# A change to a kernel

A Trainium2 kernel in raw Bass. Each change is traced through the code before it is run; then its result is given, and at the end why.

## The inputs

From the reference program:

~~~python
kernel_name = 'mk_seq_preln_d2_jaxref_r8_a4e663'
~~~

The reference program's inputs, by name, type and shape:

~~~text
L0_attn_x: float32 [4, 512, 512]
L0_attn_attn_qkvw: float32 [512, 1536]
L0_attn_attn_qkvb: float32 [1536]
L0_attn_attn_ow: float32 [512, 512]
L0_attn_attn_ob: float32 [512]
L0_ffn_q_scales: float32 [512, 16]
L0_ffn_q_vals: int32 [512, 16, 32]
L0_ffn_bias: float32 [512]
L1_attn_wq: float32 [512, 512]
L1_attn_wk: float32 [512, 512]
L1_attn_wv: float32 [512, 512]
L1_attn_wo: float32 [512, 512]
L1_ffn_k0: bool [512, 512]
L1_ffn_s0: float32 []
L1_ffn_k1: bool [512, 512]
L1_ffn_s1: float32 []
L1_ffn_k2: bool [512, 512]
L1_ffn_s2: float32 []
~~~

## The kernel

This version passes the check below. Parts that the changes do not touch are left out, as marked.

~~~python
from contextlib import ExitStack
import numpy as np
import concourse.bass as bass
from concourse import mybir
B, T, C = 4, 512, 512
HEADS = 32
HD = C // HEADS
P = 128
KT = C // P
QT = T // P
TILES = B * QT
GROUPS = B * KT
GH = P // HD
QH = 4
PARTS = 3
NEG = -1e30
SCALE = HD ** -0.5
EPS = 1e-5
EXC = round(C * 0.8)
INH = 0.8 / (1.0 - 0.8)
BLOCKS = ((0, 3), (3, 2), (5, 1))
QK_ROWS = HD * 6
MAX_ROWS = QK_ROWS + PARTS
ALU = mybir.AluOpType
ACT = mybir.ActivationFunctionType
F32 = mybir.dt.float32
F32R = mybir.dt.float32r
BF16 = mybir.dt.bfloat16
# ... lines 29 to 44 stand in the diff
    c[:, NSIN:NSIN + QT] = -np.sin(pos)
    w = np.where(np.arange(C) < EXC, 1.0, -INH).astype(np.float32).reshape(KT, P).T
    c[:, SGN_MUL:SGN_MUL + KT] = 2.0 * w
    c[:, SGN_ADD:SGN_ADD + KT] = -w
    return c
def wait(eng, sem, value):
    if not (isinstance(value, int) and value <= 0):
        eng.wait_ge(sem, value)
def gated_wait(dve, gate, sem, value):
    dve.wait_ge(sem, value)
    dve.memset(gate[:, :], 0.0)
class Memory:
    def __init__(self, nc, ctx, tag, side="left"):
        self.nc, self.ctx, self.tag, self.side, self.sems = nc, ctx, tag, side, []
    def sb(self, name, shape, dt=F32):
        return self.ctx.enter_context(self.nc.sbuf_tensor(f"{self.tag}_{name}", shape, dt, side=self.side))
    def bank(self, name):
        return self.ctx.enter_context(self.nc.psum_tensor(f"{self.tag}_{name}", [P, 512], F32))
    def sem(self, name):
        s = self.ctx.enter_context(self.nc.semaphore(f"{self.tag}_{name}"))
        self.sems.append(s)
        return s
    def clear_sems(self):
        with self.nc.Block() as block:
            @block.sync
            def _(sp):
                for s in self.sems:
                    sp.sem_clear(s)
def three_pass(pe, out, lhs_hi, lhs_lo, rhs_hi, rhs_lo, first, last):
    pe.matmul(out, lhs_hi, rhs_hi, start=first, stop=False)
    pe.matmul(out, lhs_hi, rhs_lo, start=False, stop=False)
    return pe.matmul(out, lhs_lo, rhs_hi, start=False, stop=last)
def over_batches(eng, tile):
    for qt in range(QT):
        tile(0, qt, True, True)
    with eng.Fori(1, B - 1) as b:
        for qt in range(QT):
            tile(b, qt, True, True)
    for qt in range(QT):
        tile(B - 1, qt, qt < QT - 1, qt < QT - 2)
def before(b, kt):
    return (b, kt - 1) if kt else (b - 1, QT - 1)
class QkvWeights:
    def __init__(self, nc, stack, layer, side):
        m = Memory(nc, stack, f"qkv{layer}", side)
        self.hi = m.sb("w_hi", [P, 3, KT, C], F32R)
        self.lo = m.sb("w_lo", [P, 3, KT, C], F32R)
def pre_phase(nc, layer, io, X, V, parts_dram, parts_out, const, weights):
    rope = layer == 1
    W3 = 3 * C
    w_hi, w_lo = weights.hi, weights.lo
    with ExitStack() as ctx:
        m = Memory(nc, ctx, f"pre{layer}")
        if not rope:
            w_raw = m.sb("w_raw", [P, 2, KT, C])
            bias = m.sb("bias", [P, W3])
        eps = m.sb("eps", [P, 1])
        gate = m.sb("gate", [P, 1])
        xn = m.sb("xn", [P, 2, C])
        xT_hi = m.sb("xT_hi", [P, 2, C], F32R)
        xT_lo = m.sb("xT_lo", [P, 2, C], F32R)
        stats = m.sb("stats", [P, 2, 6])
        mean_var = m.sb("mean_var", [P, 2, 2])
        std = m.sb("std", [P, 2, 1])
        rstd = m.sb("rstd", [P, 2, 1])
        qk = m.sb("qk", [P, 2, 2, C])
        turned = m.sb("turned", [P, 2, C])
        rest = m.sb("rest", [P, 2, C])
        parts = m.sb("parts", [P, 2, 2, PARTS, KT, 2 * P], BF16)
        xT_bank = m.bank("xT")
        out_bank = [m.bank(n) for n in ("q", "k", "v")]
        qkT_bank = [m.bank("qT"), m.bank("kT")]
        w_in = [m.sem(f"w_in{i}") for i in range(2)]
        bias_in, x_in = m.sem("bias_in"), m.sem("x_in")
        eps_set, w_hi_done, w_lo_done = m.sem("eps_set"), m.sem("w_hi_done"), m.sem("w_lo_done")
        ln_step, std_done, xn_done = m.sem("ln_step"), m.sem("std_done"), m.sem("xn_done")
        xT_done, xh_done, xl_done = m.sem("xT_done"), m.sem("xh_done"), m.sem("xl_done")
        mm_done = [m.sem(f"mm_{n}") for n in "qkv"]
        turn_done = [m.sem(f"turn_{n}") for n in "qk"]
        ev_done = [m.sem(f"evac_{n}") for n in "qkv"]
# ... lines 125 to 135 left out
        with nc.Block() as block:
            @block.sync
            def _(sp):
                if not rope:
# ... lines 140 to 148 left out
                    sp.dma_start(const[:, :], io["consts"]).then_inc(const_in, 16)
# ... lines 150 to 156 left out
                with sp.Fori(0, B) as b:
                    for pair in range(2):
                        for n in range(2):
                            sp.wait_ge(l_done[n], 4 * b + 2 * pair + 2)
                            for part in range(PARTS):
                                dst = parts_dram[bass.ds(4 * b, KT), n, part, :, pair * 256:pair * 256 + 256]
                                sp.dma_start(dst.rearrange("g p t -> p g t"), parts[:, pair, n, part, :, :])\
# ... lines 164 to 167 left out
            def _(act):
# ... lines 169 to 175 left out
                def turn(j, kt, n):
                    if rope:
                        act.wait_ge(mm_done[n], j + 1)
                        act.activation(turned[:, n, :], out_bank[n][:, :], ACT.Copy,
                                       scale=const[:, COS + kt:COS + kt + 1]).then_inc(turn_done[n], 1)
# ... lines 181 to 193 left out
                def tile(b, kt, xt, ln):
# ... lines 195 to 198 left out
                    if not (isinstance(j, int) and j == 0):
# ... lines 200 to 224 left out
            def _(dve):
                dve.memset(eps[:, :], EPS).then_inc(eps_set, 1)
                def ln(j, par):
# ... lines 228 to 236 left out
                    dve.tensor_scalar(xn[:, par, :], xtile(j), mean_var[:, par, 0:1], rstd[:, par, 0:1],
                                      ALU.subtract, ALU.mult).then_inc(xn_done, 1)
# ... lines 239 to 242 left out
                def evacuate(b, kt, n):
# ... lines 244 to 246 left out
                    if n == 2:
                        dve.tensor_tensor(vslice(b, kt), out_bank[2][:, :].rearrange("p (g c) -> p g c", g=KT),
                                          bias[:, 2 * C:3 * C].rearrange("p (g c) -> p g c", g=KT), ALU.add)\
                           .then_inc(ev_done[2], 1)
                    elif not rope:
                        dve.tensor_tensor(qk[:, n, par, :], out_bank[n][:, :], bias[:, n * C:(n + 1) * C], ALU.add)\
                           .then_inc(ev_done[n], 1)
                    else:
# ... lines 255 to 258 left out
                        dve.scalar_tensor_tensor(o[:, 0, :], x[:, 1, :], const[:, NSIN + kt:NSIN + kt + 1],
                                                 t[:, 0, :], ALU.mult, ALU.add)
                        dve.scalar_tensor_tensor(o[:, 1, :], x[:, 0, :], const[:, SIN + kt:SIN + kt + 1],
                                                 t[:, 1, :], ALU.mult, ALU.add).then_inc(ev_done[n], 1)
# ... lines 263 to 272 left out
                def tile(b, kt, next_x, next_ln):
# ... lines 274 to 277 left out
                    if not (isinstance(j, int) and j == 0):
# ... lines 279 to 291 left out
                            dve.tensor_tensor(w_lo[:, n, k, :], w_raw[:, n % 2, k, :], w_hi[:, n, k, :], ALU.subtract)\
                               .then_inc(w_lo_done, 1)
                        if n == 1:
                            ln(1, 1)
                else:
                    ln(1, 1)
                if not rope:
                    dve.wait_ge(const_in, 16)
                    dve.wait_ge(bias_in, 16)
                over_batches(dve, tile)
                split(B - 1, QT - 1, 1)
            @block.tensor
            def _(pe):
                ident = const[:, IDENT:IDENT + P]
                def x_transpose(j, par):
                    pe.wait_ge(xn_done, j + 1)
                    wait(pe, xl_done, j)
                    for k in range(KT):
                        t = pe.transpose(xT_bank[:, k * P:(k + 1) * P], xn[:, par, k * P:(k + 1) * P], ident)
                    t.then_inc(xT_done, 1)
                def project(j, par, n):
                    wait(pe, ev_done[n], j)
                    for k in range(KT):
                        if not rope and isinstance(j, int) and j == 0:
                            pe.wait_ge(w_lo_done, KT * n + k + 1)
                        mm = three_pass(pe, out_bank[n][:, :], xT_hi[:, par, k * P:(k + 1) * P],
                                        xT_lo[:, par, k * P:(k + 1) * P], w_hi[:, n, k, :],
                                        w_lo[:, n, k, :], k == 0, k == KT - 1)
                    mm.then_inc(mm_done[n], 1)
                def qk_transpose(j, par, n):
                    pe.wait_ge(ev_done[n], j + 1)
                    wait(pe, r_done[n], j)
                    for g in range(KT):
                        t = pe.transpose(qkT_bank[n][:, g * P:(g + 1) * P], qk[:, n, par, g * P:(g + 1) * P], ident)
                    t.then_inc(qkT_done[n], 1)
                def tile(b, kt, next_x, _):
                    j, par = 4 * b + kt, kt % 2
                    first = isinstance(j, int) and j == 0
                    pe.wait_ge(xl_done, j + 1)
                    project(j, par, 0)
                    if next_x:
                        x_transpose(j + 1, 1 - par)
                    if not first:
                        qk_transpose(j - 1, 1 - par, 1)
                    project(j, par, 1)
                    project(j, par, 2)
                    qk_transpose(j, par, 0)
                if not rope:
                    pe.wait_ge(const_in, 16)
                x_transpose(0, 0)
                over_batches(pe, tile)
                qk_transpose(TILES - 1, (TILES - 1) % 2, 1)
        m.clear_sems()
def split_by_pool(pool, hi, lo, raw, step, n):
    pool.tensor_scalar(hi, raw, 1.0, None, ALU.mult).then_inc(step, 1)
    pool.wait_ge(step, n + 1)
    pool.tensor_tensor(lo, raw, hi, ALU.subtract).then_inc(step, 1)
    pool.wait_ge(step, n + 2)
def token_tile(heads, b, qt):
    return heads[:, bass.ds(b * (QT * C), QT * C)].rearrange("p (g q c) -> p g q c", g=KT, q=QT)[:, :, qt, :]
class Post0Weights:
    def __init__(self, nc, stack):
        m = Memory(nc, stack, "post0w")
        self.hi = m.sb("w_hi", [P, 2, KT, C], F32R)
        self.lo = m.sb("w_lo", [P, 2, KT, C], F32R)
        self.bias = m.sb("bias", [P, 2, C])
        self.a_tile = m.sb("a_tile", [P, 2, C])
    def stage(self, m):
        self.raw = m.sb("w_raw", [P, 2, KT, C])
        self.codes = m.sb("codes", [P, KT, C], I32)
        self.scales = m.sb("scales", [P, KT, C])
        self.w_in = [m.sem(f"w_in{i}") for i in range(3)]
        self.step, self.bias_added = m.sem("w_step"), m.sem("bias_added")
    def load(self, sp, io):
        sp.dma_start(self.raw[:, 0, :, :], io["L0_attn_attn_ow"].rearrange("(k p) n -> p k n", p=P)).then_inc(self.w_in[0], 16)
        sp.dma_start(self.codes[:, :, :], io["L0_ffn_q_vals"].rearrange("(k p) n -> p k n", p=P)).then_inc(self.w_in[1], 16)
        for k in range(KT):
            for s in range(4):
                sp.dma_start(self.scales[32 * s:32 * s + 32, k, :],
                             io["L0_ffn_q_scales"][4 * k + s:4 * k + s + 1, :].to_broadcast([32, C]))\
# ... lines 372 to 390 stand in the diff
        pool.tensor_tensor(x, x, self.bias[:, 0, :], ALU.add)
class Post1Weights:
    def __init__(self, nc, stack):
        m = Memory(nc, stack, "post1w")
        self.hi = m.sb("w_hi", [P, KT, C], F32R)
        self.lo = m.sb("w_lo", [P, KT, C], F32R)
        self.signs = m.sb("signs", [P, 3, KT, C], F32R)
        self.s_in = m.sb("s_in", [P, 3])
        self.s2x = m.sb("s2x", [P, 3])
        self.a_tile = m.sb("a_tile", [P, 2, C])
    def stage(self, m):
        self.raw = m.sb("w_raw", [P, KT, C])
        self.bits = m.sb("bits", [P, 3, KT, C], U8)
        self.w_in = [m.sem(f"w_in{i}") for i in range(2)]
        self.step = m.sem("w_step")
    def load(self, sp, io):
        sp.dma_start(self.raw[:, :, :], io["L1_attn_wo"].rearrange("(k p) n -> p k n", p=P)).then_inc(self.w_in[0], 16)
        for n in range(3):
# ... lines 409 to 425 stand in the diff
    SPAN = 1 if causal else 2
    with ExitStack() as stack:
        m = Memory(nc, stack, f"att{layer}", "right")
        q_rows = m.sb("q_rows", [P, 4, QH, T], BF16)
        k_rows = m.sb("k_rows", [P, 4, QH, T], BF16)
        v_group = m.sb("v_group", [P, 2, QT, GH, 2 * HD])
        probs = m.sb("probs", [P, 2, QH, T])
        row_max = m.sb("row_max", [P, 2, QT, QH])
        max_rest = m.sb("max_rest", [P, QT, QH])
        zeros = m.sb("zeros", [P, QT, QH])
        max_parts = m.sb("max_parts", [P, QT, PARTS, QH], BF16)
        max_rows = m.sb("max_rows", [PARTS * QH, 2, T], BF16)
# ... lines 438 to 444 stand in the diff
        else:
            s_banks = stack.enter_context(nc.psum_tensor(f"att{layer}_s", [P, QT, 512], F32))
            s_bank = [s_banks[:, qt, :] for qt in range(QT)]
        S_ORDER = (0, 2, 1, 3) if causal else (0, 1, 2, 3)
        def with_bank(i):
            return max(i + 1, 2) if causal else i - i % SPAN + SPAN
        ST_BANKS = 3 if causal else 2
        st_bank = [m.bank(f"st{i}") for i in range(ST_BANKS)]
        o_bank = m.bank("o")
        t_bank = m.bank("t")
        t_half = t_bank[:, :].bitcast(BF16)
        consts_set, ones_set = m.sem("consts_set"), m.sem("ones_set")
        qk_in = [m.sem(f"qk_in{i}") for i in range(4)]
        s_tile, s_max = m.sem("s_tile"), m.sem("s_max")
# ... lines 459 to 465 stand in the diff
        def st_use(s, h):
            slot = 4 * (s % 2) + h
            last = max(i for i in range(slot - 8, slot) if i % 8 % ST_BANKS == slot % ST_BANKS)
            return st_bank[slot % ST_BANKS], slot - last
        def loads(t, par):
            return 8 * QK_DMAS * (t - par) + 16 * QK_DMAS
        post.stage(m)
        a_in = m.sem("a_in")
        with nc.Block() as block:
            def over_groups(eng, group, head, tail):
                for t in range(head):
                    group(t, t % 2)
                pairs = (GROUPS - head - tail) // 2
                with eng.Fori(0, pairs) as i:
                    group(2 * i + head, head % 2)
                    group(2 * i + head + 1, (head + 1) % 2)
                for t in range(head + 2 * pairs, GROUPS):
                    group(t, t % 2)
            @block.sync
            def _(sp):
                def load(t, par, quad):
                    buf = 2 * par + quad
                    for k_part, (at, count) in enumerate(BLOCKS):
                        for rows, n in ((q_rows, 0), (k_rows, 1)):
                            for i in range(count):
                                src = parts_dram[bass.ds(t, 1), n, k_part if n else i, quad * 64:quad * 64 + 64, :]
                                sp.dma_start(rows[(at + i) * HD:(at + i + 1) * HD, buf, :, :],
                                             src.rearrange("o (h d) t -> d (o h) t", d=HD)).then_inc(qk_in[buf], 16)
                def place_max(v, par, quad):
                    sp.wait_ge(max_copied, v + 1)
                    for part in range(PARTS):
                        sp.dma_start(q_rows[QK_ROWS + part:QK_ROWS + part + 1, 2 * par + quad, :, :],
                                     max_rows[part * QH:(part + 1) * QH, quad, :]).then_inc(max_in[quad], 16)
                def group(t, par):
                    static = isinstance(t, int)
                    place_max(2 * t + 1, par, 1)
                    if not static or t + 2 < GROUPS:
                        sp.wait_ge(st_tile, 16 * (2 * t + 1))
                        load(t + 2, par, 0)
                    if not static or t + 1 < GROUPS:
                        place_max(2 * t + 2, 1 - par, 0)
                    if not static or t + 2 < GROUPS:
                        sp.wait_ge(st_tile, 16 * (2 * t + 2))
                        load(t + 2, par, 1)
                for t in range(2):
                    for quad in range(2):
                        load(t, t, quad)
                for pair in range(2):
                    sp.wait_ge(parts_out[pair], B * 96)
                place_max(0, 0, 0)
                post.load(sp, io)
                over_groups(sp, group, 1, 3)
                sp.wait_ge(ctx_done, 2 * KT)
                for qt in range(2):
                    sp.dma_start(post.a_tile[:, qt, :].rearrange("p (g c) -> p g c", g=KT),
                                 token_tile(heads, 0, qt)).then_inc(a_in, 16)
                sp.wait_ge(a_in, 32)
            @block.gpsimd
            def _(pool):
                for par in range(2):
                    pool.memset(v_group[:, par, :, :, :], 1.0).then_inc(ones_set, 1)
                for buf in range(4):
                    pool.wait_ge(ones_set, 2 + buf)
                    pool.memset(k_rows[QK_ROWS:MAX_ROWS, buf, :, :], -1.0).then_inc(ones_set, 1)
                pool.wait_ge(ones_set, 6)
                pool.memset(zeros[:, :, :], 0.0).then_inc(ones_set, 1)
                pool.wait_ge(ones_set, 7)
                def max_split(v, quad):
                    pool.wait_ge(s_max, 16 * (v + 1))
                    wait(pool, maxT_done, v)
                    pool.tensor_tensor(max_parts[:, :, 0, :], row_max[:, quad, :, :], zeros[:, :, :], ALU.add)\
                        .then_inc(part_step, 1)
                    pool.wait_ge(part_step, 3 * v + 1)
                    pool.tensor_tensor(max_rest[:, :, :], row_max[:, quad, :, :], max_parts[:, :, 0, :], ALU.subtract)\
                        .then_inc(part_step, 1)
                    pool.wait_ge(part_step, 3 * v + 2)
                    pool.tensor_tensor(max_parts[:, :, 1, :], max_rest[:, :, :], zeros[:, :, :], ALU.add)\
                        .then_inc(part_step, 1)
                    pool.wait_ge(part_step, 3 * v + 3)
                    pool.tensor_tensor(max_parts[:, :, 2, :], max_rest[:, :, :], max_parts[:, :, 1, :], ALU.subtract)\
                        .then_inc(parts_ready, 1)
                def group(t, par):
                    wait(pool, pv_done, STEPS * (t - 1))
                    src = heads[:, bass.ds(t * C, C)].rearrange("p (k h d) -> p k h d", k=QT, h=GH)
# ... lines 550 to 570 stand in the diff
                        dve.wait_ge(s_tile, 16 * v + 4 * h + with_bank(i))
                        src = s_bank[qt] if causal else s_banks[:, qt:qt + SPAN, :]
                        dve.reduce_max(row_max[:, quad, qt:qt + SPAN, h:h + 1], src, AX_X)\
                           .then_inc(s_max, SPAN)
                def normalize(v, t, quad):
                    dve.wait_ge(oT_done, v + 1)
                    o = t_bank[:, :].rearrange("p (q h d) -> p q h d", q=QT, h=QH)
                    dve.reciprocal(sums[:, :, :], o[:, :, :, HD]).then_inc(sums_done, 1)
                    dve.wait_ge(sums_done, v + 1)
                    dst = heads[:, bass.ds(t * C, C)].rearrange("p (q c) -> p q c", q=QT)
                    dst = dst[:, :, quad * 64:quad * 64 + 64].rearrange("p q (h d) -> p q h d", h=QH)
                    inv = sums[:, :, :].unsqueeze(3).to_broadcast([P, QT, QH, HD])
                    dve.tensor_tensor(dst, o[:, :, :, 0:HD], inv, ALU.mult).then_inc(ctx_done, 1)
                def group(t, par):
                    static = isinstance(t, int)
                    for s in range(STEPS):
                        if not static or t + 1 < GROUPS:
                            head_max(2 * t + 2 + s // QH, s // QH, s % QH)
                        if s == 2 and not (static and t == 0):
                            normalize(2 * t - 1, t - 1, 1)
                        if s == 6:
                            normalize(2 * t, t, 0)
                for s in range(STEPS):
                    head_max(s // QH, s // QH, s % QH)
                over_groups(dve, group, 1, 1)
                normalize(2 * GROUPS - 1, GROUPS - 1, 1)
            @block.scalar
            def _(act):
                def copy_max(v, quad):
                    act.wait_ge(maxT_done, v + 1)
                    act.activation(max_rows[:, quad, :], t_half[0:PARTS * QH, 0:T], ACT.Copy).then_inc(max_copied, 1)
                def copy_out(v, step):
                    act.wait_ge(pv_done, step + 1)
                    act.activation(o_rows[:, :], o_bank[:, :], ACT.Copy).then_inc(o_copied, 1)
                def group(t, par):
                    first = isinstance(t, int) and t == 0
                    last = isinstance(t, int) and t + 1 == GROUPS
                    for s in range(STEPS):
                        k = s % QT
                        q0 = k * P if causal else 0
                        for h in range(QH):
                            act.wait_ge(st_tile, 4 * STEPS * t + 4 * s + h + 1)
                            act.activation(probs[:, s % 2, h, q0:T], st_use(s, h)[0][:, q0:T], ACT.Exp, scale=SCALE)\
                               .then_inc(exp_done, 1)
                            if s == 1 and h == 0 and not first:
                                copy_out(2 * t - 1, STEPS * t - 1)
                            if s == 2 and h == 0:
                                copy_max(2 * t + 1, 1)
                            if s == 5 and h == 0:
                                copy_out(2 * t, STEPS * t + 3)
                            if s == 6 and h == 0 and not last:
                                copy_max(2 * t + 2, 0)
                copy_max(0, 0)
                over_groups(act, group, 1, 1)
                copy_out(2 * GROUPS - 1, STEPS * GROUPS - 1)
            @block.tensor
            def _(pe):
                pe.wait_ge(consts_set, 2)
                def score_tile(v, buf, h, i):
                    qt = S_ORDER[i]
                    n = (qt + 1) * P if causal else T
                    wait(pe, s_max, 16 * v + 4 * h - QT + with_bank(i))
# ... lines 633 to 639 stand in the diff
                    q0 = k * P if causal else 0
# ... lines 641 to 649 stand in the diff
                    q0 = k * P if causal else 0
                    step = STEPS * t + s
# ... lines 652 to 658 stand in the diff
                    mm.then_inc(pv_done, 1)
                def max_transpose(v):
                    pe.wait_ge(parts_ready, v + 1)
                    wait(pe, max_copied, v)
                    wait(pe, ctx_done, v - 2)
                    for qt in range(QT):
                        t = pe.transpose(t_half[0:PARTS * QH, qt * P:(qt + 1) * P],
                                         max_parts[:, qt, :, :], identb[:, :])
                    t.then_inc(maxT_done, 1)
                def out_transpose(v, maxima):
                    pe.wait_ge(o_copied, v + 1)
                    pe.wait_ge(max_copied, maxima)
                    wait(pe, ctx_done, v)
                    for qt in range(QT):
                        t = pe.transpose(t_bank[:, qt * P:(qt + 1) * P], o_rows[:, qt * P:(qt + 1) * P],
                                         const[:, IDENT:IDENT + P])
                    t.then_inc(oT_done, 1)
                def group(t, par):
                    first = isinstance(t, int) and t == 0
                    last = isinstance(t, int) and t + 1 == GROUPS
                    for s in range(STEPS):
                        quad = s // QT
                        if s % QT == 0:
                            if not last:
                                pe.wait_ge(qk_in[2 * (1 - par) + quad], loads(t + 1, 1 - par))
                            pe.wait_ge(max_in[quad], 16 * PARTS * (t + 1))
                        for h in range(ST_BANKS):
                            shifted_tile(t, s, 2 * par + quad, h)
                        if not last:
                            for i in range(QT):
                                score_tile(2 * t + 2 + quad, 2 * (1 - par) + quad, s % QT, i)
                        for h in range(ST_BANKS, QH):
                            shifted_tile(t, s, 2 * par + quad, h)
                        if s > 0:
                            weigh(t, par, s - 1)
                        elif not first:
                            weigh(t - 1, 1 - par, STEPS - 1)
                        if s == 1:
                            max_transpose(2 * t + 1)
                        if s == 2 and not first:
                            out_transpose(2 * t - 1, 2 * t + 2)
                        if s == 5 and not last:
                            max_transpose(2 * t + 2)
                        if s == 6:
                            out_transpose(2 * t, 2 * t + 2 if last else 2 * t + 3)
                for quad in range(2):
                    pe.wait_ge(qk_in[quad], loads(0, 0))
                    for h in range(QH):
                        for i in range(QT):
                            score_tile(quad, quad, h, i)
                pe.wait_ge(ones_set, 6)
                max_transpose(0)
                over_groups(pe, group, 1, 1)
                weigh(GROUPS - 1, 1, STEPS - 1)
                out_transpose(2 * GROUPS - 1, 2 * GROUPS)
        m.clear_sems()
def fetch_outputs(sp, heads, a_tile, b, qt, a_in, aT_done):
    j = QT * b + qt
    wait(sp, aT_done, j - 1)
    sp.dma_start(a_tile[:, qt % 2, :].rearrange("p (g c) -> p g c", g=KT), token_tile(heads, b, qt))\
      .then_inc(a_in[qt % 2], 16)
def outputs_in(b, qt):
    return 16 * (b * (QT // 2) + qt // 2)
def low_part(dve, out, bank, high):
    return dve.tensor_tensor(out, bank, high, ALU.subtract)
def post0_phase(nc, io, X, heads, const, weights, qkv):
    w_hi, w_lo, bias, a_tile = weights.hi, weights.lo, weights.bias, weights.a_tile
    with ExitStack() as stack:
        m = Memory(nc, stack, "post0")
        eps = m.sb("eps", [P, 1])
        gate = m.sb("gate", [P, 1])
        aT_hi = m.sb("aT_hi", [P, 2, C], F32R)
        aT_lo = m.sb("aT_lo", [P, 2, C], F32R)
        xT_hi = m.sb("xT_hi", [P, 2, C], F32R)
        xT_lo = m.sb("xT_lo", [P, 2, C], F32R)
        xn = m.sb("xn", [P, 2, C])
        stats = m.sb("stats", [P, 6])
        mean_var = m.sb("mean_var", [P, 2])
        std = m.sb("std", [P, 1])
        rstd = m.sb("rstd", [P, 1])
        next_raw = m.sb("next_raw", [P, 2, KT, C])
        aT_bank, xT_bank = m.bank("aT"), m.bank("xT")
        o_bank = [m.bank(f"o{i}") for i in range(2)]
        f_bank = [m.bank(f"f{i}") for i in range(2)]
# ... lines 743 to 751 left out
        with nc.Block() as block:
            @block.sync
            def _(sp):
# ... lines 755 to 758 left out
                def tile(b, qt, one, two):
                    if two:
                        fetch_outputs(sp, heads, a_tile, b + (qt + 2) // QT, (qt + 2) % QT, a_in, aT_done)
                    if isinstance(b, int) and b == B - 1 and qt == 0:
# ... lines 763 to 767 left out
            def _(pool):
                def next_high(n):
                    pool.wait_ge(next_in, 16 * (n + 1))
                    pool.tensor_scalar(qkv.hi[:, n, :, :], next_raw[:, n % 2, :, :], 1.0, None, ALU.mult)\
                        .then_inc(next_split, 1)
                def next_low(n):
                    pool.wait_ge(next_split, 2 * n + 1)
                    pool.tensor_tensor(qkv.lo[:, n, :, :], next_raw[:, n % 2, :, :], qkv.hi[:, n, :, :], ALU.subtract)\
                        .then_inc(next_split, 1)
                def tile(b, qt, one, two):
                    j = QT * b + qt
                    pool.wait_ge(xn_done, j + 1)
                    pool.tensor_tensor(xtile(j), xtile(j), bias[:, 1, :], ALU.add).then_inc(bias_added, 1)
                    if isinstance(b, int) and b == 0:
# ... lines 782 to 787 left out
                    if isinstance(b, int) and b == B - 1:
# ... lines 789 to 796 left out
            def _(act):
                def high(out, bank, ready, j, done):
                    act.wait_ge(ready, j + 1)
                    act.activation(out, bank, ACT.Copy).then_inc(done, 1)
# ... lines 801 to 818 left out
            def _(dve):
# ... lines 820 to 823 left out
                def attended(j, par):
                    dve.wait_ge(o_done, j + 1)
                    dve.tensor_tensor(xtile(j), o_bank[par][:, :], xtile(j), ALU.add).then_inc(o_read, 1)
# ... lines 827 to 830 left out
                def normalized(j, par):
# ... lines 832 to 835 left out
                    dve.tensor_scalar(xn[:, par, :], xtile(j), mean_var[:, 0:1], rstd[:, 0:1],
                                      ALU.subtract, ALU.mult).then_inc(xn_done, 1)
                def final(j, par):
                    dve.wait_ge(bias_added, j + 1)
                    dve.wait_ge(f_done, j + 1)
                    dve.tensor_tensor(xtile(j), f_bank[par][:, :], xtile(j), ALU.add).then_inc(x_final, 1)
                def tile(b, qt, one, two):
# ... lines 843 to 851 left out
                    if not (isinstance(j, int) and j == 0):
# ... lines 853 to 860 left out
            def _(pe):
                ident = const[:, IDENT:IDENT + P]
# ... lines 863 to 874 left out
                def product(bank, hi, lo, w, done):
                    for k in range(KT):
                        mm = three_pass(pe, bank[:, :], hi[:, k * P:(k + 1) * P], lo[:, k * P:(k + 1) * P],
                                        w_hi[:, w, k, :], w_lo[:, w, k, :], k == 0, k == KT - 1)
                    mm.then_inc(done, 1)
# ... lines 880 to 887 left out
                def tile(b, qt, one, two):
# ... lines 889 to 894 left out
                    if not (isinstance(j, int) and j == 0):
# ... lines 896 to 902 left out
def post1_phase(nc, X, heads, const, out, weights):
    a_tile, signs, s_in, s2x = weights.a_tile, weights.signs, weights.s_in, weights.s2x
    with ExitStack() as stack:
# ... lines 906 to 910 left out
        act_hi = m.sb("act_hi", [P, 3, KT, T], F32R)
        act_lo = m.sb("act_lo", [P, 3, KT, T], F32R)
        relu = m.sb("relu", [P, KT, T])
# ... lines 914 to 918 left out
        aT_bank = m.bank("aT")
        xT_bank = [m.bank(f"xT{i}") for i in range(2)]
        o_bank = [m.bank(f"o{i}") for i in range(2)]
        h_bank = [m.bank(f"h{i}") for i in range(2)]
# ... lines 923 to 933 left out
        with nc.Block() as block:
# ... lines 935 to 1008 left out
            def _(dve):
# ... lines 1010 to 1013 left out
                def attended(j, par):
                    dve.wait_ge(o_done, j + 1)
                    dve.tensor_tensor(xtile(j), o_bank[par % 2][:, :], xtile(j), ALU.add).then_inc(o_read, 1)
# ... lines 1017 to 1020 left out
                def normalized(j, par):
# ... lines 1022 to 1024 left out
                    dve.tensor_scalar(xn[:, par, :], xtile(j), mean_var[:, 0:1], rstd[:, 0:1],
                                      ALU.subtract, ALU.mult).then_inc(xn_done, 1)
# ... lines 1027 to 1031 left out
                def batch(b, more):
# ... lines 1033 to 1058 left out
                    for qt in range(QT):
                        dve.wait_ge(h_done, BANKS * b + 2 * KT + qt + 1)
                        dve.scalar_tensor_tensor(xtile(QT * b + qt), h_bank[qt % 2][:, :], s_in[:, 2:3],
                                                 xtile(QT * b + qt), ALU.mult, ALU.add).then_inc(x_final, 1)
# ... lines 1063 to 1071 left out
            def _(pe):
                ident = const[:, IDENT:IDENT + P]
# ... lines 1074 to 1079 left out
                def attended(j, par):
                    pe.wait_ge(al_done, j + 1)
                    wait(pe, o_read, j - 1)
                    for k in range(KT):
                        mm = three_pass(pe, o_bank[par][:, :], aT_hi[:, par, k * P:(k + 1) * P],
                                        aT_lo[:, par, k * P:(k + 1) * P], weights.hi[:, k, :], weights.lo[:, k, :],
                                        k == 0, k == KT - 1)
                    mm.then_inc(o_done, 1)
                def bank_free(b, use):
                    if use < 2:
                        wait(pe, x_final, QT * b - 1 + use)
                    elif use < 2 * KT + 2:
# ... lines 1092 to 1094 left out
                def layer(b, n, outputs):
                    for o in outputs:
                        bank_free(b, KT * n + o)
                        for k in range(KT):
                            if n:
                                pe.wait_ge(hl_done, 2 * KT * b + KT * (n - 1) + k + 1)
                            w = signs[:, n, k, o * P:(o + 1) * P]
                            pe.matmul(h_bank[o % 2][:, :], w, act_hi[:, n, k, :], start=(k == 0), stop=False)
                            mm = pe.matmul(h_bank[o % 2][:, :], w, act_lo[:, n, k, :], start=False, stop=(k == KT - 1))
                        mm.then_inc(h_done, 1)
                def last_layer(b):
                    for qt in range(QT):
                        bank_free(b, 2 * KT + qt)
                        for k in range(KT):
                            pe.wait_ge(hl_done, 2 * KT * b + KT + k + 1)
                            w = signs[:, 2, k, :]
                            pe.matmul(h_bank[qt % 2][:, :], act_hi[:, 2, k, qt * P:(qt + 1) * P], w,
                                      start=(k == 0), stop=False)
                            mm = pe.matmul(h_bank[qt % 2][:, :], act_lo[:, 2, k, qt * P:(qt + 1) * P], w,
                                           start=False, stop=(k == KT - 1))
                        mm.then_inc(h_done, 1)
# ... lines 1116 to 1150 left out
def build(nc, io, out, phases=6):
    parts_dram = [nc.dram_tensor(f"qk_parts{i}", [GROUPS, 2, PARTS, P, T], BF16, kind="Internal").ap() for i in range(2)]
    with ExitStack() as ctx:
        m = Memory(nc, ctx, "main")
        X = m.sb("x", [P, TILES * C])
        const = m.sb("const", [P, CONSTS])
        parts_out = [[m.sem(f"parts_out{i}{n}") for n in range(2)] for i in range(2)]
        heads = m.sb("heads", [P, TILES * C])
        with ExitStack() as stack:
            pre_phase(nc, 0, io, X, heads, parts_dram[0], parts_out[0], const, QkvWeights(nc, stack, 0, "right"))
        with ExitStack() as qkv_stack:
            with ExitStack() as stack:
                post = Post0Weights(nc, stack)
                if phases > 1:
                    attention_phase(nc, 0, io, X, heads, parts_dram[0], parts_out[0], const, post)
                qkv = QkvWeights(nc, qkv_stack, 1, "right")
                if phases > 2:
                    post0_phase(nc, io, X, heads, const, post, qkv)
            if phases > 3:
                pre_phase(nc, 1, io, X, heads, parts_dram[1], parts_out[1], const, qkv)
        with ExitStack() as stack:
            post = Post1Weights(nc, stack)
            if phases > 4:
                attention_phase(nc, 1, io, X, heads, parts_dram[1], parts_out[1], const, post)
            if phases > 5:
                post1_phase(nc, X, heads, const, out, post)
TURNED = ("L0_ffn_q_scales", "L0_ffn_q_vals", "L1_attn_wq", "L1_attn_wk", "L1_attn_wv")
ROWS = ("L0_attn_attn_qkvb", "L0_attn_attn_ob", "L0_ffn_bias", "L1_ffn_s0", "L1_ffn_s1", "L1_ffn_s2")
def lay_out(inputs):
    arrays = {}
    for name, a in inputs.items():
        a = np.asarray(a)
        if name in TURNED:
            a = a.reshape(C, -1).T
        elif name == "L1_attn_wo":
            a = a.T
        elif name in ROWS:
            a = a.reshape(1, -1)
        arrays[name] = np.ascontiguousarray(a)
    arrays["consts"] = table_of_constants()
    return arrays
def kernel(**inputs):
# ... lines 1193 to 1198 left out
    out = nc.dram_tensor("out", (B, T, C), F32, kind="ExternalOutput").ap()
# ... lines 1200 to 1202 left out
~~~

## The check

Each version is built for the chip and then run in the instruction-level simulator with its race detector on. The run must end, and the outputs must be finite and agree with the reference within bounds. A version can fail by a data race, a semaphore race, a deadlock, NaN or inf, wrong values, a read of memory that it has not written, or a refusal by the build. The simulator fills memory that was never written with NaN and refuses most reads of bytes that still belong to an earlier tile.

## Change 1, to the kernel above

~~~diff
--- before.py
+++ after.py
@@ -29,16 +29,15 @@
 I32 = mybir.dt.int32
 U8 = mybir.dt.uint8
 AX_X = mybir.AxisListType.X
-IDENT, MASK_S, MASK_ST = 0, P, 2 * P
-COS, SIN, NSIN = 3 * P, 3 * P + QT, 3 * P + 2 * QT
-SGN_MUL, SGN_ADD = 3 * P + 3 * QT, 3 * P + 3 * QT + KT
-CONSTS = 3 * P + 3 * QT + 2 * KT
+IDENT, MASK = 0, P
+COS, SIN, NSIN = 2 * P, 2 * P + QT, 2 * P + 2 * QT
+SGN_MUL, SGN_ADD = 2 * P + 3 * QT, 2 * P + 3 * QT + KT
+CONSTS = 2 * P + 3 * QT + 2 * KT
 def table_of_constants():
     c = np.zeros((P, CONSTS), np.float32)
     r = np.arange(P)
     c[:, IDENT:IDENT + P] = np.eye(P)
-    c[:, MASK_S:MASK_S + P] = np.where(r[None, :] > r[:, None], NEG, 0.0)
-    c[:, MASK_ST:MASK_ST + P] = np.where(r[:, None] > r[None, :], NEG, 0.0)
+    c[:, MASK:MASK + P] = np.where(r[None, :] > r[:, None], NEG, 0.0)
     pos = np.arange(T, dtype=np.float32).reshape(QT, P).T
     c[:, COS:COS + QT] = np.cos(pos)
     c[:, SIN:SIN + QT] = np.sin(pos)
@@ -372,19 +371,19 @@
                   .then_inc(self.w_in[1], 16)
         for n, name in enumerate(("L0_attn_attn_ob", "L0_ffn_bias")):
             sp.dma_start(self.bias[:, n, :], io[name].to_broadcast([P, C])).then_inc(self.w_in[2], 16)
-    def prepare(self, pool, part, const):
-        if part == 0:
+    def prepare(self, pool, t, s, const):
+        if (t, s) == (0, 0):
             pool.wait_ge(self.w_in[0], 16)
             split_by_pool(pool, self.hi[:, 0, :, :], self.lo[:, 0, :, :], self.raw[:, 0, :, :], self.step, 0)
             pool.wait_ge(self.w_in[2], 32)
-        elif part == 1:
+        if (t, s) == (1, 0):
             pool.wait_ge(self.w_in[1], 16 * 17)
             pool.tensor_scalar(self.raw[:, 1, :, :], self.codes[:, :, :], -128.0, None, ALU.add).then_inc(self.step, 1)
             pool.wait_ge(self.step, 3)
             pool.tensor_tensor(self.raw[:, 1, :, :], self.raw[:, 1, :, :], self.scales[:, :, :], ALU.mult)\
                 .then_inc(self.step, 1)
             pool.wait_ge(self.step, 4)
-        else:
+        if (t, s) == (2, 0):
             split_by_pool(pool, self.hi[:, 1, :, :], self.lo[:, 1, :, :], self.raw[:, 1, :, :], self.step, 4)
     def add_bias(self, pool, t, X):
         x = X[:, bass.ds(t * C, C)]
@@ -409,17 +408,19 @@
             sp.dma_start(self.bits[:, n, :, :], io[f"L1_ffn_k{n}"].rearrange("(k p) n -> p k n", p=P))\
               .then_inc(self.w_in[1], 16)
             sp.dma_start(self.s_in[:, n:n + 1], io[f"L1_ffn_s{n}"].to_broadcast([P, 1])).then_inc(self.w_in[1], 16)
-    def prepare(self, pool, part, const):
-        if part == 0:
+    def prepare(self, pool, t, s, const):
+        if t == 0 and s >= KT:
+            k = s - KT
             pool.wait_ge(self.w_in[0], 16)
-            split_by_pool(pool, self.hi[:, :, :], self.lo[:, :, :], self.raw[:, :, :], self.step, 0)
+            split_by_pool(pool, self.hi[:, k, :], self.lo[:, k, :], self.raw[:, k, :], self.step, 2 * k)
+        if t == 1 and s == 0:
             pool.wait_ge(self.w_in[1], 96)
             pool.tensor_scalar(self.s2x[:, :], self.s_in[:, :], 2.0, None, ALU.mult)
-        for n in ((), (0,), (1, 2))[part]:
-            for k in range(KT):
-                mul = const[:, SGN_MUL + k:SGN_MUL + k + 1] if n else 2.0
-                add = const[:, SGN_ADD + k:SGN_ADD + k + 1] if n else -1.0
-                pool.tensor_scalar(self.signs[:, n, k, :], self.bits[:, n, k, :], mul, add, ALU.mult, ALU.add)
+        if t == 1 or (t == 2 and s < KT):
+            n, k = 2 * (t - 1) + s // KT, s % KT
+            mul = const[:, SGN_MUL + k:SGN_MUL + k + 1] if n else 2.0
+            add = const[:, SGN_ADD + k:SGN_ADD + k + 1] if n else -1.0
+            pool.tensor_scalar(self.signs[:, n, k, :], self.bits[:, n, k, :], mul, add, ALU.mult, ALU.add)
 def attention_phase(nc, layer, io, X, heads, parts_dram, parts_out, const, post):
     causal = layer == 1
     STEPS = 2 * QT
@@ -438,7 +439,7 @@
         sums = m.sb("sums", [P, QT, QH])
         o_rows = m.sb("o_rows", [P, T])
         identb = m.sb("identb", [P, P], BF16)
-        maskb = m.sb("maskb", [P, 2, P], BF16)
+        maskb = m.sb("maskb", [P, P], BF16)
         if causal:
             s_wide, s_narrow, s_both = m.bank("s_3"), m.bank("s_1"), m.bank("s_0_2")
             s_bank = [s_both[:, 3 * P:], s_narrow[:, 0:2 * P], s_both[:, 0:3 * P], s_wide[:, :]]
@@ -459,7 +460,7 @@
         part_step, parts_ready, maxT_done = m.sem("part_step"), m.sem("parts_ready"), m.sem("maxT_done")
         max_copied = m.sem("max_copied")
         max_in = [m.sem(f"max_in{i}") for i in range(2)]
-        st_tile, exp_done, pv_done = m.sem("st_tile"), m.sem("exp_done"), m.sem("pv_done")
+        st_tile, exp_done, masked, pv_done = m.sem("st_tile"), m.sem("exp_done"), m.sem("masked"), m.sem("pv_done")
         v_ready, o_copied, oT_done = m.sem("v_ready"), m.sem("o_copied"), m.sem("oT_done")
         sums_done, ctx_done = m.sem("sums_done"), m.sem("ctx_done")
         QK_DMAS = 12
@@ -550,21 +551,26 @@
                     for k in range(QT):
                         copy = pool.tensor_copy(v_group[:, par, k, :, 0:HD], src[:, k, :, :])
                     copy.then_inc(v_ready, 1)
-                    if isinstance(t, int) and t < 3:
-                        post.prepare(pool, t, const)
                     if not causal:
                         post.add_bias(pool, t, X)
-                    if not isinstance(t, int) or t + 1 < GROUPS:
-                        max_split(2 * t + 2, 0)
-                        max_split(2 * t + 3, 1)
+                    for s in range(STEPS):
+                        if causal:
+                            pool.wait_ge(exp_done, 4 * STEPS * t + 4 * s + 4)
+                            q0 = s % QT * P
+                            diagonal = probs[:, s % 2, :, q0:q0 + P]
+                            pool.affine_select(diagonal, diagonal, [[0, QH], [1, P]], ALU.is_ge, 0.0, base=0,
+                                               channel_multiplier=-1).then_inc(masked, 1)
+                        if isinstance(t, int) and t < 3:
+                            post.prepare(pool, t, s, const)
+                        if s % QH == QH - 1 and (not isinstance(t, int) or t + 1 < GROUPS):
+                            max_split(2 * t + 2 + s // QH, s // QH)
                 max_split(0, 0)
                 max_split(1, 1)
                 over_groups(pool, group, 3, 1)
             @block.vector
             def _(dve):
                 dve.tensor_copy(identb[:, :], const[:, IDENT:IDENT + P]).then_inc(consts_set, 1)
-                dve.tensor_copy(maskb[:, :, :], const[:, MASK_S:MASK_S + 2 * P].rearrange("p (a c) -> p a c", a=2))\
-                   .then_inc(consts_set, 1)
+                dve.tensor_copy(maskb[:, :], const[:, MASK:MASK + P]).then_inc(consts_set, 1)
                 def head_max(v, quad, h):
                     for i in range(0, QT, SPAN):
                         qt = S_ORDER[i]
@@ -633,7 +639,7 @@
                     mm = pe.matmul(s_bank[qt], q_rows[0:QK_ROWS, buf, h, qt * P:(qt + 1) * P],
                                    k_rows[0:QK_ROWS, buf, h, 0:n], start=True, stop=not causal)
                     if causal:
-                        mm = pe.matmul(s_bank[qt][:, n - P:n], identb[:, :], maskb[:, 0, :], start=False, stop=True)
+                        mm = pe.matmul(s_bank[qt][:, n - P:n], identb[:, :], maskb[:, :], start=False, stop=True)
                     mm.then_inc(s_tile, 1)
                 def shifted_tile(t, s, buf, h):
                     k = s % QT
@@ -641,9 +647,7 @@
                     bank, back = st_use(s, h)
                     wait(pe, exp_done, 4 * STEPS * t + 4 * s + h - back + 1)
                     mm = pe.matmul(bank[:, q0:T], k_rows[0:MAX_ROWS, buf, h, k * P:(k + 1) * P],
-                                   q_rows[0:MAX_ROWS, buf, h, q0:T], start=True, stop=not causal)
-                    if causal:
-                        mm = pe.matmul(bank[:, q0:q0 + P], identb[:, :], maskb[:, 1, :], start=False, stop=True)
+                                   q_rows[0:MAX_ROWS, buf, h, q0:T], start=True, stop=True)
                     mm.then_inc(st_tile, 1)
                 def weigh(t, par, s):
                     k = s % QT
@@ -652,7 +656,10 @@
                     if k == 0:
                         wait(pe, o_copied, 2 * t + s // QT)
                         pe.wait_ge(v_ready, t + 1)
-                    pe.wait_ge(exp_done, 4 * step + 4)
+                    if causal:
+                        pe.wait_ge(masked, step + 1)
+                    else:
+                        pe.wait_ge(exp_done, 4 * step + 4)
                     for h in range(QH):
                         mm = pe.matmul(o_bank[32 * h:32 * h + 32, q0:T], v_group[:, par, k, s // QT * QH + h, :],
                                        probs[:, s % 2, h, q0:T], start=(k == 0), stop=(k == QT - 1))
~~~

### Trace

1. The hunks, in order.
 - Constants: `MASK_S` and `MASK_ST` become one `MASK`; the COS, SIN, NSIN and SGN offsets drop by P.
 - `Post0Weights.prepare` is keyed by `(t, s)` at (0,0), (1,0), (2,0). It touches `hi`, `lo`, `raw`, `codes`, `scales`, `w_in`, `step`.
 - `Post1Weights.prepare` is spread over s: `hi/lo[:, k]`, `s2x`, `signs`.
 - `maskb` shrinks to [P, P].
 - New semaphore `masked`.
 - Pool `group`: `prepare` moves below `add_bias` into a loop over s; `affine_select` on `probs` is added; `max_split` moves to s = 3 and 7.
 - DVE fills the smaller `maskb`.
 - `score_tile` reads `maskb[:, :]`.
 - `shifted_tile` loses its mask matmul.
 - `weigh` waits on `masked` when causal.

2. Constants. CONSTS = 256 + 12 + 8 = 276. IDENT covers 0..127, MASK 128..255, COS 256..259, SIN 260..263, NSIN 264..267, SGN_MUL 268..271, SGN_ADD 272..275. There is no overlap. DVE makes two increments of `consts_set`, and PE waits for 2. Closed.

3. Is the select the same mask? `probs` has keys on partitions and queries on the free axis. The removed `MASK_ST` masked where r[:, None] > r[None, :], that is key > query. The affine value is q - p with `[[0, QH], [1, P]]` and multiplier -1, kept where >= 0. Key 5, query 3 gives -2 and becomes 0; key 3, query 3 gives 0 and is kept. The columns are q0..q0+127, q0 = (s % 4)·128, where the removed matmul wrote. The operand is fp32 in SBUF and PSUM is not involved, so GpSimd may touch it.

4. Matmul flags. The shifted matmul is now alone in its group with `start=True, stop=True`. The written range q0:T equals the exp's read range q0:T. Closed by those slices.

5. Is `probs` ordered between ACT, Pool and PE? Pool waits `exp_done >= 32t + 4s + 4`: for t=0, s=0 it is 4, for t=0, s=7 it is 32, and for t=15, s=7 it is 512 = 16·32. These match four increments per step. `masked` rises once per step, and `weigh` waits step + 1. The next writer of slot s % 2 is the exp of step s+2, which waits for the `st_tile` of step s+2. PE issues that tile after `weigh(s)`, which ran in PE's step s+1; the Trainium skill's TensorE page states that matmuls start and complete in program order. So select, weigh, st_tile, exp form a chain.

6. Can the new Pool order deadlock? In group t at s=3, Pool increments `masked` first, then `max_split(2t+2)` waits `s_max >= 16(2t+3)`. PE emits those score tiles in steps 0..3, with only `weigh(2)` needing `masked` by then. DVE's `normalize(2t-1)` at s=2 needs `out_transpose` at PE s=2, which needs `copy_max(2t+1)`, which needs `max_transpose(2t+1)` at PE s=1. That needs `parts_ready` 2t+2, produced by Pool at s=7 of group t-1, or by the prologue for t=0. PE s=5 needs `parts_ready` 2t+3, made by Pool at s=3. `max_split(2t+3)` at s=7 needs `maxT_done` 2t+3, given by `max_transpose(2t+2)` at PE s=5. PE at s=7 needs `masked` only through step 6. The last group skips the splits on both sides. No cycle appears.

7. Post1 prepare. At t=0, s=4..7, k=0..3, step values are 2k: the waits are 1,2 for k=0 and 7,8 for k=3, matching the increments. At t=1, s=0, `w_in[1] >= 96` covers six DMAs of 16. Signs: t=1 gives n=0 for s=0..3 and n=1 for s=4..7; t=2, s=0..3 gives n=2. All twelve slices are written.

8. Post0 prepare. Step counts: (0,0) gives 2, (1,0) gives 3 and 4, (2,0) starts at n=4 and waits 5 and 6. `w_in[1] >= 16·17` covers codes plus 16 scale DMAs. The counts hold.

9. Does anything else depend on the place of `prepare`? Before, for layer 0 and t=0, Pool ran `post.prepare(pool, 0, const)`, which ended with `pool.wait_ge(self.w_in[2], 32)`, and then `post.add_bias(pool, t, X)`. `add_bias` is `x = X[:, bass.ds(t * C, C)]` followed by `pool.tensor_tensor(x, x, self.bias[:, 0, :], ALU.add)`, with no wait of its own. Now `add_bias` is called before the loop over s, so in group 0 it reads `self.bias[:, 0, :]` ahead of that wait, which sits in `(t, s) == (0, 0)`.

10. Does an earlier Pool wait cover the bias DMA? The bias is loaded by `sp.dma_start(self.bias[:, n, :], ...).then_inc(self.w_in[2], 16)`, the last pair in `post.load`, after raw, codes and 16 scale DMAs. SP issues `post.load` after `place_max(0, 0, 0)`. Pool's earlier waits are `ones_set` 2..7; `s_max` 16 and 32; `maxT_done` 1; and `part_step` 1..6 at the values 3v+1..3v+3. At t=0, `wait(pool, pv_done, -8)` emits nothing. `s_max` and `maxT_done` come from score tiles and `max_transpose(0)`, both before the copy of maxima that SP waits for, so neither follows the bias DMA. The Trainium skill's DMA page says data is known to have landed only at the full completion count; here no count is awaited at all.

11. What does the read meet? SP starts loading only after max copy 0, and the bias is behind eighteen DMAs, while Pool has one more split and four small copies to go. The read therefore probably meets old bytes. Post0's `bias` lies 32 KiB past `heads` on the left side; `pre0` tensors there (`w_raw` 16 KiB, `bias` 6 KiB, `xn`, `xT_hi`, `xT_lo` 4 KiB each, then `stats` and `qk`) held finite values mostly, so the content is stale rather than surely NaN. Whichever way the timing falls, DMA write and Pool read are unordered. X tile 0 would also carry a wrong bias.

12. Weighing. The masking chain, the counts and the progress argument hold. The unordered access to `self.bias` in layer 0, group 0 is present on every schedule and is met before any output comparison. Stale values (F) or a refused read (G) are secondary readings of the same fault. The forecast is a data race on the bias buffer between the SP-issued DMA and Pool's `add_bias`.

Verdict before the run: it fails with a data race (chance of passing: 4 in 100).

### Result

The version read memory that it had not written, or went out of bounds.

~~~text
RuntimeError: Attempt to read data for sbuf tensor post0w_bias (id: 28) accessed memory that's potentially conflicting with
  - pre0_xT_lo (line 59, 
~~~

## Trying a fix

Steps 9 to 11 found this: the read of `post0w_bias` is `add_bias` in group 0, ahead of `pool.wait_ge(self.w_in[2], 32)`. Its bytes, 32 KiB past `heads`, still belong to `pre0_xT_lo`; the message is cut after line 59. `add_bias` must follow `prepare` at s = 0.

~~~diff
--- before.py
+++ after.py
@@ -552,6 +552,4 @@
                         copy = pool.tensor_copy(v_group[:, par, k, :, 0:HD], src[:, k, :, :])
                     copy.then_inc(v_ready, 1)
-                    if not causal:
-                        post.add_bias(pool, t, X)
                     for s in range(STEPS):
                         if causal:
@@ -563,4 +561,6 @@
                         if isinstance(t, int) and t < 3:
                             post.prepare(pool, t, s, const)
+                        if not causal and s == 0:
+                            post.add_bias(pool, t, X)
                         if s % QH == QH - 1 and (not isinstance(t, int) or t + 1 < GROUPS):
                             max_split(2 * t + 2 + s // QH, s // QH)
~~~

In group 0, Pool now passes `w_in[2] >= 32` before the first bias read, and later groups follow in program order. Each X slice still gets one addition, before the splits at s = 3 and 7, so no count changes. SP's `post.load` precedes the rest of its group work, so the wait adds no cycle. The remaining risk is a fault that layer 0 hid, chiefly in layer 1's `affine_select` and `masked` chain, which the trace found closed. Chance of passing: 88 in 100.

The patched version passed the check.

The run confirms that `add_bias` placed behind `prepare` at s = 0 passes the check in both layers; the patched version was not run on a chip. This cures the fault. It restores the kernel's order of prepare, add, split in the first three groups, and gives up nothing of the change: the spread `prepare` steps, `affine_select` and `masked` all stay. The printed code shows no other place to mend.

## Why change 1 failed

The deciding rule is the check's: most reads of bytes that still belong to an earlier tile are refused. Before the change, Pool's program order protected the read: `post.prepare(pool, t, const)` ended its part 0 with the wait on `w_in[2]`, and `add_bias` stood after it.

A chip would be harmed too: the Trainium skill's DMA page says data has landed only at the full count, and none was awaited, so stale bytes can be added into `X`.

The trace in hindsight. Steps 9 to 11 reach the real cause. The false step is 12, "Stale values (F) or a refused read (G) are secondary readings of the same fault."

It assumed that the race would be reported before the read itself was examined. Step 11 had already found that "The read therefore probably meets old bytes" and had listed `xT_lo` among the earlier tensors there. The check states that most such reads are refused, and here the refusal came at the read, before any race was reported. Step 11's weighing of finite against NaN content does not decide this result: the owner of the bytes does, whatever they hold. It left `eps` and `gate` out of its list, which does not undo the overlap. The conclusions of the masking and progress steps, 3 to 6, stand on recount; the patched version keeps those lines and passes. One aside in step 6 is false, "with only `weigh(2)` needing `masked` by then": PE issues the score tiles of step 3 before `weigh(2)`, and after `weigh(0)`, `weigh(1)` and, past group 0, the last weighing of the group before. Pool has passed the selects for all of these when it reaches the split at s = 3, so no cycle follows.

To carry over. When a wait moves later in an engine's program, check each consumer left in front of it. If the first read comes before the load has landed in a buffer that reuses freed space, sum the offsets to see whose bytes it meets: this simulator can refuse that read before any race is reported.
